# A change to a kernel

A Trainium2 kernel in raw Bass. Each change is traced through the code before it is run; then its result is given, and at the end why.

## The inputs

The reference program's inputs, by name, type and shape:

~~~text
x: float32 [128, 128, 256]
adj: float32 [128, 128, 128]
L0_gnn_W1: float32 [512, 256]
L0_gnn_b1: float32 [512]
L0_gnn_gamma: float32 [512]
L0_gnn_beta: float32 [512]
L0_gnn_W2: float32 [256, 512]
L0_gnn_b2: float32 [256]
L1_gnn_W: float32 [256, 256]
L1_gnn_a: float32 [512, 1]
L2_gnn_Wv: float32 [256, 256]
L2_gnn_bv: float32 [256]
L2_gnn_aw: float32 [512, 1]
L2_gnn_ab: float32 [1]
L2_gnn_Wk: float32 [3, 256, 256]
L2_gnn_bk: float32 [3, 256]
L3_gnn_W_qk: float32 [128, 256]
L3_gnn_W_v: float32 [256, 256]
~~~

## The kernel

This version passes the check below. Parts that the changes do not touch are left out, as marked.

~~~python
from contextlib import ExitStack
import concourse.bass as bass
from concourse import mybir
F32 = mybir.dt.float32
F32R = mybir.dt.float32r
ALU = mybir.AluOpType
ACT = mybir.ActivationFunctionType
AX_X = mybir.AxisListType.X
# ... lines 9 to 14 stand in the diff
P = 128
class Round:
    def __init__(self, i, groups, G, steady=False):
        self.i, self.G, self.total, self.steady = i, G, groups * G, steady
        def has(n):
            return steady or 0 <= n < groups
        self.has = lambda d: has(i + d)
        self.has_next, self.has_front, self.has_mid = has(i + 1), has(i), has(i - 1)
        self.has_late, self.has_tail = has(i - 2), has(i - 3)
    def _value(self, n, k):
        v = n * self.G + k
        if self.steady:
            return v
        return None if v <= 0 else min(v, self.total)
    def group(self, d, k):
# ... lines 30 to 36 left out
    def mid(self, k):
        return self._value(self.i - 1, k)
# ... lines 39 to 42 left out
    def loads(self, n):
        return (n + 1) * 16
def wait(eng, sem, value):
    if value is not None:
        eng.wait_ge(sem, value)
def gnn_stack(nc, x, adjT, w1T, w2T, cols, rows, l1_w, l2_wv, l2_wk, wvT, wqkT, out):
    N, C, D = x.shape
    DH = w1T.shape[1]
    KC = D // P
    HC = DH // P
    G = 4
# ... lines 54 to 56 left out
    ATT = wqkT.shape[1] // 2
    assert C == P and G * C == 512 and GROUPS > FIRST_STEADY + 1
# ... lines 59 to 61 left out
    for name, n in (("b2", D), ("a1", D), ("a2", D), ("aw1", D), ("aw2", D), ("bv", D), ("bk0", D), ("bk1", D),
# ... lines 63 to 66 left out
    with ExitStack() as ctx:
        def sb(name, *shape):
            return ctx.enter_context(nc.sbuf_tensor(name, [P, *shape], F32))
        def split(name, *shape):
            return [ctx.enter_context(nc.sbuf_tensor(f"{name}_{part}", [P, *shape], F32R)) for part in ("hi", "lo")]
        def sem(name):
            return ctx.enter_context(nc.semaphore(name))
        ps = ctx.enter_context(nc.psum_tensor("ps", [P, 8, 512], F32))
        ident = sb("ident", P)
        ones = sb("ones", P)
        mean_w = sb("mean_w", P)
# ... lines 78 to 90 left out
        adj_f = sb("adj_f", G, C)
        adj_m = sb("adj_m", G, C)
        adj_l = sb("adj_l", G, C)
        inc_T = sb("inc_T", G, C)
        cnt = sb("cnt", 2, G)
        binc_T = sb("binc_T", G, C + 1)
        pen = sb("pen", G, C)
# ... lines 98 to 105 left out
        s_sb = sb("s_sb", G, C)
        gt = sb("gt", G, C)
        nmr = sb("nmr", 2, G)
        yTs = split("yT", KC, G * C)
        hT = sb("hT", HC, G * C)
        hTs = split("hT", HC, G * C)
        sq = sb("sq", HC, G * C)
        hst = sb("hst", G)
        hmean = sb("hmean", 2, G)
        z = sb("z", G, D)
        x1 = sb("x1", G, D)
        h = sb("h", G, D)
        h1Ts = split("h1T", G, KC, C)
        wh12 = sb("wh12", G, 2)
        q = sb("q", G, C)
        qmax = sb("qmax", G)
        pT = sb("pT", G, C)
        unread = sb("unread", 6, G)
        zsum = sb("zsum", G)
        rz = sb("rz", G)
        wh = sb("wh", G, D)
        el = sb("el", G, D)
        x2 = sb("x2", G, D)
# ... lines 129 to 136 stand in the diff
        rsum = sb("rsum", 2, G)
        x3n = sb("x3n", G, D)
        x3 = sb("x3", G, D)
        h3Ts = split("h3T", G, KC, C)
        vqk = sb("vqk", G, D + 2 * ATT)
        qak = sb("qak", G, ATT)
        wrow = sb("wrow", G)
        wex = sb("wex", C)
        wsm = sb("wsm", 4)
        wn = sb("wn", G)
        wcol = sb("wcol", G)
        x4 = sb("x4", G, D)
        def stage(buffer, at, dims, *sizes):
            flat = buffer[:].rearrange("p a b -> p (a b)")
# ... lines 151 to 157 left out
        raw_l1 = stage(p10, 0, "c n", KC, D)
# ... lines 159 to 161 left out
        raw_rows = stage(p10, 4 * D, "n", 4 * D)[0:1]
        raw_bv = stage(el, 0, "n", D)[0:1]
        raw_bk = stage(el, D, "n", D)[0:3]
        bv_rep = stage(zb, 0, "n", D)
        scrap = stage(zb, D, "n", D)
        names = """
        x_loaded adj_f_loaded adj_m_loaded adj_l_loaded stored
        rows_loaded cols_loaded w1_loaded w2_loaded b2_loaded l1_loaded wv_loaded wk_loaded l3_loaded
        consts_made pool_zero rows_used table_loaded w1_ready w2_scaled w2_bias w2_mean w2_centred w2_hi w2_ready
        weights_hi weights_lo q_scaled a_spread aw_spread dotted cols_hi cols_ready
        counted inv_b binc_ready pen_ready x_read
        st0 ag0 h0_ready var0 rs0_ready xb_ready
        s_ready s_copied deg_a deg_b deg_ready rd_spread gt_ready nm0 nmr_ready filled res0_ready
        yT_ready yT_copied yT_lo u_ready hT_ready hT_hi hT_lo sq_step sq_half sq_done hsums_ready zr_ready hst_ready hm_a hvar_ready vare_h rsh_ready z_ready
# ... lines 176 to 189 stand in the diff
            return ps[:, BANK[name][k], :]
        def bank_pair(name, g):
            return ps[:, BANK[name][g // 2], (g % 2) * D:(g % 2 + 1) * D]
        def four(name):
            b = BANK[name]
            return ps[:, b[0]:b[3] + 1:b[1] - b[0]]
        def rounds(eng, body, first=None):
            if first:
                first(Round(-1, GROUPS, G))
            for i in range(FIRST_STEADY):
                body(Round(i, GROUPS, G))
            with eng.Fori(FIRST_STEADY, GROUPS - 1) as i:
# ... lines 202 to 207 stand in the diff
                return t[n * G:(n + 1) * G].rearrange("g p d -> p g d")
            return t[bass.ds(n * G, G)].rearrange("g p d -> p g d")
        @block.sync
        def _(sp):
            def chunked(w):
                return w.rearrange("(c p) n -> p c n", p=P)
            def row(name):
                a, n = R[name]
                return rows[:, a:a + n]
            sp.dma_start(adj_f[:], group(adjT, 0)).then_inc(S["adj_f_loaded"], 16)
            sp.dma_start(x_in[:], group(x, 0)).then_inc(S["x_loaded"], 16)
            sp.dma_start(cols_sb[:], cols).then_inc(S["cols_loaded"], 16)
            sp.dma_start(raw_w2, chunked(w2T)).then_inc(S["w2_loaded"], 16)
            sp.dma_start(raw_w1, chunked(w1T)).then_inc(S["w1_loaded"], 16)
            sp.dma_start(b2m1[:], row("b2").broadcast_to((P, D))).then_inc(S["b2_loaded"], 16)
            sp.dma_start(raw_rows, rows[:, R["a1"][0]:R["a1"][0] + 4 * D]).then_inc(S["rows_loaded"], 16)
            sp.dma_start(raw_bv, row("bv")).then_inc(S["rows_loaded"], 16)
            for k in range(3):
                sp.dma_start(raw_bk[k:k + 1], row(f"bk{k}")).then_inc(S["rows_loaded"], 16)
            sp.dma_start(c0[:, 1:2], row("ab").broadcast_to((P, 1))).then_inc(S["rows_loaded"], 16)
            sp.dma_start(raw_l1, chunked(l1_w)).then_inc(S["l1_loaded"], 16)
            sp.dma_start(raw_wv, chunked(l2_wv)).then_inc(S["wv_loaded"], 16)
            for k in range(3):
                sp.dma_start(raw_wk[:, k], chunked(l2_wk[2 - k])).then_inc(S["wk_loaded"], 16)
            sp.dma_start(raw_l3[:, :, 0:D], chunked(wvT)).then_inc(S["l3_loaded"], 16)
            sp.dma_start(raw_l3[:, :, D:], chunked(wqkT)).then_inc(S["l3_loaded"], 16)
            def body(r):
                if r.has_next:
                    if r.steady or r.i >= 0:
                        wait(sp, S["pen_ready"], r.front(G))
                        wait(sp, S["binc_ready"], r.front(G))
                        sp.dma_start(adj_f[:], group(adjT, r.i + 1)).then_inc(S["adj_f_loaded"], 16)
                        wait(sp, S["h0_ready"], r.front(G))
                        wait(sp, S["xb_ready"], r.front(G))
                        sp.dma_start(x_in[:], group(x, r.i + 1)).then_inc(S["x_loaded"], 16)
                if r.has_tail:
# ... lines 244 to 249 stand in the diff
                    sp.wait_ge(S["adj_l_loaded"], r.loads(r.i - 1))
                if r.has_front:
                    sp.dma_start(adj_m[:], group(adjT, r.i)).then_inc(S["adj_m_loaded"], 16)
            rounds(sp, body)
            sp.wait_ge(S["stored"], 16 * GROUPS)
        @block.tensor
        def _(pe):
            def product(dst, lhsT, rhs, chunks):
                for c in range(chunks):
                    last = pe.matmul(dst, lhsT(c), rhs(c), start=(c == 0), stop=(c == chunks - 1))
                return last
            def split_product(dst, lhsT, rhs, chunks, late, *lo_ready):
                high_passes(dst, lhsT, rhs, chunks, late)
                for sem_, value in lo_ready:
# ... lines 264 to 269 left out
            def low_pass(dst, lhsT, rhs, chunks, late):
                for c in range(chunks):
                    last = pe.matmul(dst, lhsT(1 - late, c), rhs(late, c), start=False, stop=(c == chunks - 1))
                return last
            def row_sum(dst, col, rhs):
                product(dst, lambda c: col(c).broadcast_to((P, P)), rhs, HC).then_inc(S["w2_bias"], 1)
# ... lines 276 to 296 left out
            def next_s(r, b):
# ... lines 298 to 303 left out
                for g in (2 * b, 2 * b + 1):
                    pe.wait_ge(S["binc_ready"], r.next(g + 1))
                    product(bank("s", b)[:, (g % 2) * (C + 1):(g % 2 + 1) * (C + 1)],
                            lambda c: inc_T[:, g, :], lambda c: binc_T[:, g, :], 1).then_inc(S["s_ready"], 1)
            def spread(dst, col):
                return pe.transpose(dst, col.broadcast_to((P, P)), ident[:])
            def next_d(r):
# ... lines 311 to 314 left out
                for g in range(G):
                    last = spread(bank("d")[:, g * C:(g + 1) * C], deg[:, 2, g:g + 1])
                last.then_inc(S["rd_spread"], G)
            def next_y(r, c):
# ... lines 319 to 325 left out
                for g in range(G):
                    pe.wait_ge(S["h0_ready"], r.next(g + 1))
                    last = product(bank("y", c)[:, g * C:(g + 1) * C], lambda k: h0[:, g, c * P:(c + 1) * P],
                                   lambda k: gt[:, g, :], 1)
                last.then_inc(S["yT_ready"], 2)
            def front_w1(r, hc):
# ... lines 332 to 346 left out
                split_product(bank("u", hc), lambda a, c: w1s[a][:, c, hc * P:(hc + 1) * P],
                              lambda b, c: yTs[b][:, c, :], KC,
                              1, (S["yT_lo"], r.front(G))).then_inc(S["u_ready"], 1)
            def late_h3(r, b):
# ... lines 351 to 354 left out
                elif b == 1:
                    wait(pe, S["zb_ready"], r.mid(G))
# ... lines 357 to 359 left out
            def mid_h2(r, b):
# ... lines 361 to 368 left out
                transposes(S["h2_ready"], r.mid, "h2", S["h2T_ready"], b)
            def front_h1(r, b):
                if b == 0:
                    wait(pe, S["wcol_ready"], r.tail(G))
                    if not r.has_tail:
# ... lines 374 to 383 left out
            def transposes(h_ready, value, name, ready, b):
                for g in (2 * b, 2 * b + 1):
                    pe.wait_ge(h_ready, value(g + 1))
                    for c in range(KC):
                        last = pe.transpose(bank(name, b)[:, ((g % 2) * KC + c) * P:((g % 2) * KC + c + 1) * P],
                                            h[:, g, c * P:(c + 1) * P], ident[:])
                    last.then_inc(ready, 1)
            def mid_p2(r, g):
# ... lines 392 to 394 left out
                pe.wait_ge(S["h2T_copied"], r.mid(2 * (g // 2) + 2))
                if g == 0:
                    wait(pe, S["h2T_lo"], r.mid(2))
                elif g == 1:
                    wait(pe, S["x2_ready"], r.mid(G))
                elif g == 2:
                    wait(pe, S["qak_ready"], r.tail(G))
                    if not r.has_tail:
# ... lines 403 to 405 left out
                split_product(bank("p2", g)[:, 0:D + 2], lambda a, c: h2Ts[a][:, g, c, :],
                              lambda b, c: wl2s[b][:, c, K2:K2 + D + 2], KC,
                              0, (S["h2T_lo"], r.mid(2 * (g // 2) + 2))).then_inc(S["p2_ready"], 1)
            def mid_p10(r, g):
                if not r.steady and r.i == 1:
                    pe.wait_ge(S["weights_lo"], 4)
                    pe.wait_ge(S["cols_ready"], 5)
                if g == 0:
                    wait(pe, S["yT_lo"], r.front(G))
                    if not r.has_front:
                        wait(pe, S["vqk_copied"], r.tail(G))
                elif g == 1:
                    wait(pe, S["p2_copied"], r.mid(3))
                elif g == 2:
                    wait(pe, S["p2_copied"], r.mid(G))
                elif g == 3:
                    wait(pe, S["x1_ready"], r.front(2))
                    if not r.has_front:
                        wait(pe, S["p10_copied"], r.mid(2))
                pe.wait_ge(S["h2T_copied"], r.mid(2 * (g // 2) + 2))
# ... lines 426 to 437 stand in the diff
            def front_w2(r, g):
                if not r.steady and r.i == 0:
                    pe.wait_ge(S["w2_ready"], 3)
                if g == 0:
                    wait(pe, S["wex_ready"], r.tail(G))
                    if not r.has_tail:
                        wait(pe, S["x2_ready"], r.mid(2))
                elif g == 1:
                    wait(pe, S["hT_ready"], r.front(G))
                elif g == 2:
                    wait(pe, S["h2T_lo"], r.mid(G))
                    if not r.has_mid:
                        wait(pe, S["hT_hi"], r.front(3))
                elif g == 3:
                    wait(pe, S["p2_copied"], r.mid(1))
# ... lines 453 to 459 left out
            def front_sums(r, g):
                pe.wait_ge(S["sq_done"], r.front(G))
                product(bank("z", g)[:, D + 2:D + 3], lambda c: sq[:, 0, g * C:(g + 1) * C],
                        lambda c: mean_w[:, 0:1], 1).then_inc(S["hsums_ready"], 1)
            def mid_ap(r, g):
                pe.wait_ge(S["al_ready"], r.mid(G))
                pe.wait_ge(S["p2_copied"], r.mid(g + 1))
# ... lines 467 to 478 left out
                elif g == 3:
                    wait(pe, S["z_ready"], r.front(3))
                    if not r.has_front:
                        wait(pe, S["h2T_lo"], r.mid(G))
                product(bank("ap", g)[:, 0:D + 1], lambda c: alT[:, g, :], lambda c: p2[:, g, :],
                        1).then_inc(S["ap_ready"], 1)
            def late_vqk(r, g):
                if not r.steady and r.i == 2:
                    pe.wait_ge(S["weights_lo"], 5)
                if g == 0:
                    wait(pe, S["z_ready"], r.front(G))
                    if not r.has_front:
                        wait(pe, S["p2_copied"], r.mid(1))
# ... lines 492 to 509 left out
            def front_c2(r, g):
                if g == 0:
                    wait(pe, S["p10_copied"], r.mid(2))
                elif g == 2:
                    wait(pe, S["h3T_lo"], r.late(G))
                    if not r.has_late:
                        wait(pe, S["zb_ready"], r.mid(G))
# ... lines 517 to 555 left out
            def front_b1(r):
# ... lines 557 to 562 left out
                for g in range(G):
                    last = spread(bank("b1")[:, g * C:(g + 1) * C], wh12[:, g, 0:1])
                last.then_inc(S["b1_spread"], G)
            def front_att(r, g):
# ... lines 567 to 572 left out
                product(bank_pair("att", g), lambda c: pT[:, g, :],
                        lambda c: wh[:, g, :], 1).then_inc(S["att_ready"], 1)
            def late_ak(r):
                pe.wait_ge(S["vqk_copied"], r.late(G))
                pe.wait_ge(S["adj_l_loaded"], r.loads(r.i - 2))
# ... lines 578 to 580 left out
                for g in range(G):
                    last = product(bank("ak")[:, g * ATT:(g + 1) * ATT], lambda c: adj_l[:, g, :],
                                   lambda c: vqk[:, g, D + ATT:D + 2 * ATT], 1)
                last.then_inc(S["ak_ready"], G)
            def tail_row(r):
# ... lines 586 to 589 left out
                pe.transpose(bank("row")[0:G, 0:C], wrow[:], ident[:]).then_inc(S["wT_ready"], G)
            def tail_turn(r):
                pe.wait_ge(S["wn_ready"], r.tail(G))
                wait(pe, S["p10_copied"], r.mid(3))
                if not r.has_mid:
                    wait(pe, S["vqk_copied"], r.tail(G))
                pe.transpose(bank("turn")[:, 0:G], wex[0:G, :], ident[0:G, 0:G]).then_inc(S["wback_ready"], G)
            def body(r):
# ... lines 598 to 602 left out
                if r.has_mid:
                    mid_h2(r, 0)
                    mid_h2(r, 1)
                    mid_p10(r, 0)
                if r.has_tail:
                    tail_row(r)
                if r.has_mid:
                    mid_p2(r, 0)
                    mid_p2(r, 1)
                    mid_p2(r, 2)
                    mid_p2(r, 3)
                if r.has_front:
                    front_w2(r, 2)
                if not r.steady and r.i == 0:
                    second_rows(r)
# ... lines 618 to 625 stand in the diff
                    front_w2_low(r, 0)
                    front_w2_low(r, 1)
                    front_w2_low(r, 2)
                    front_sums(r, 0)
                    front_sums(r, 1)
                    front_sums(r, 2)
                    front_w2_low(r, 3)
                    front_sums(r, 3)
                if r.has_mid:
                    mid_p10(r, 1)
                if r.has_late:
                    late_h3(r, 0)
                if r.has_mid:
# ... lines 639 to 650 stand in the diff
                    front_c2(r, 0)
                    front_c2(r, 1)
                if r.has_late:
                    late_vqk(r, 0)
                if r.has_front:
                    front_c2(r, 2)
                    front_c2(r, 3)
                if r.has_mid:
                    mid_p10(r, 3)
                if r.has_late:
                    late_vqk(r, 1)
                if r.has_next:
                    next_s(r, 0)
                if r.has_mid:
# ... lines 665 to 709 left out
        def _(act):
            def scaled(dst, src, scale):
                return act.activation(dst, src, ACT.Copy, scale=scale)
# ... lines 713 to 722 left out
            def copy_u(r, hc):
                act.wait_ge(S["u_ready"], r.front(hc + 1))
                kinds = [(hT, "hT_ready"), (hTs[0], "hT_hi")]
                for dst, ready in kinds[::-1] if hc == HC - 1 else kinds:
                    act.activation(dst[:, hc, :], bank("u", hc), ACT.Relu,
                                   bias=cols_sb[:, 0, hc:hc + 1]).then_inc(S[ready], 1)
            def tail_exp(r):
                act.wait_ge(S["wmax_ready"], r.tail(G))
                act.activation(wex[0:G, :], bank("row")[0:G, 0:C], ACT.Exp, bias=wsm[0:G, 0:1],
                               accum_out=wsm[0:G, 1:2]).then_inc(S["wex_ready"], G)
            def copy_h2T(r, b):
                act.wait_ge(S["h2T_ready"], r.mid(2 * b + 2))
                act.activation(h2Ts[0][:, 2 * b:2 * b + 2], bank("h2", b), ACT.Relu).then_inc(S["h2T_copied"], 2)
            def copy_h1T(r, b):
                act.wait_ge(S["h1T_ready"], r.front(2 * b + 2))
                act.activation(h1Ts[0][:, 2 * b:2 * b + 2], bank("h1", b), ACT.Relu).then_inc(S["h1T_copied"], 2)
            def weigh(r, b):
                act.wait_ge(S["wcol_ready"], r.tail(G))
                if r.steady or r.i > 3:
                    act.wait_ge(S["stored"], r.loads(r.i - 4))
                for g in (2 * b, 2 * b + 1):
                    scaled(x4[:, g, :], vqk[:, g, 0:D], wcol[:, g:g + 1]).then_inc(S["vw_ready"], 1)
# ... lines 745 to 759 stand in the diff
                act.activation(x3[:], x3n[:], ACT.Copy).then_inc(S["x3_moved"], G)
            def norm_x(r, b):
                act.wait_ge(S["nmr_ready"], r.next(G))
                wait(act, S["res0_ready"], r.front(G))
                for g in (2 * b, 2 * b + 1):
                    act.activation(h0[:, g, :], x_in[:, g, :], ACT.Relu, bias=nmr[:, 1, g:g + 1],
                                   scale=rs[:, 0, g:g + 1]).then_inc(S["h0_ready"], 1)
            def copy_s(r, b):
                act.wait_ge(S["s_ready"], r.next(2 * b + 2))
                act.activation(s_sb[:, 2 * b:2 * b + 2, :],
                               bank("s", b)[:, 0:2 * (C + 1)].rearrange("p (g c) -> p g c", g=2)[:, :, 0:C],
                               ACT.Copy).then_inc(S["s_copied"], 2)
            def relu_p0(r):
                act.wait_ge(S["vb_ready"], r.mid(G))
                act.activation(p0, p0, ACT.Relu).then_inc(S["relu_ready"], G)
# ... lines 775 to 778 left out
            def softmax(r, b):
                act.wait_ge(S["lr_ready"], r.front(2 * b + 2))
                for g in (2 * b, 2 * b + 1):
                    act.activation(pT[:, g, :], pT[:, g, :], ACT.Exp, bias=qmax[:, g:g + 1],
                                   accum_out=zsum[:, g:g + 1]).then_inc(S["pT_ready"], 1)
            def elu_exp(r, b):
                act.wait_ge(S["ea_ready"], r.front(2 * b + 2))
                act.activation(bank("att", b), bank("att", b), ACT.Exp).then_inc(S["el_ready"], 2)
            def copy_h3T(r, b):
                act.wait_ge(S["h3T_ready"], r.late(2 * b + 2))
                act.activation(h3Ts[0][:, 2 * b:2 * b + 2], bank("h3", b), ACT.Relu).then_inc(S["h3T_copied"], 2)
# ... lines 790 to 792 left out
            def copy_p10(r, g):
                wait(act, S["x3_ready"], r.late(G))
                act.wait_ge(S["rs2_ready"], r.mid(G))
                act.wait_ge(S["p10_ready"], r.mid(g + 1))
                scaled(p10[:, g, :], bank("p10", g), rs[:, 2, g:g + 1]).then_inc(S["p10_copied"], 1)
            def body(r):
# ... lines 799 to 803 left out
                    copy_h2T(r, 0)
                if r.has_front:
                    copy_u(r, 3)
                if r.has_mid:
                    copy_h2T(r, 1)
                    copy_p10(r, 0)
                if r.has_tail:
                    tail_exp(r)
                if r.has_front:
                    square(r, 0)
                    square(r, 1)
                if not r.steady and r.i == 0:
                    wide_hi()
                if r.has_mid:
                    copy_p2(r, 0)
# ... lines 819 to 830 stand in the diff
                if r.has_tail:
                    weigh(r, 0)
                    weigh(r, 1)
                if r.has_late:
                    copy_vqk(r, 0)
                if r.has_mid:
                    copy_p10(r, 3)
                if r.has_next:
                    copy_s(r, 0)
                if r.has_late:
                    copy_vqk(r, 1)
                if r.has_front:
                    copy_h1T(r, 0)
                if r.has_next:
                    copy_s(r, 1)
# ... lines 846 to 891 left out
            act.activation(c0[:, 5:6], ones[:, 0:1], ACT.Exp).then_inc(S["table_loaded"], 1)
# ... lines 893 to 903 left out
        def _(pool):
            def rsqrt(layer, src, ready, value, mid, done):
                pool.wait_ge(ready, value)
                pool.tensor_scalar(var_e[:, layer, :], src, 0.0, EPS_LN, ALU.max, ALU.add).then_inc(mid, G)
# ... lines 908 to 914 left out
            def add_squares(r, k):
                pool.wait_ge(S["sq_step"], r.front(2 * k + 2))
                pool.tensor_tensor(sq[:, 2 * k, :], sq[:, 2 * k, :], sq[:, 2 * k + 1, :],
                                   ALU.add).then_inc(S["sq_half"], G // 2)
            def join_squares(r):
                pool.wait_ge(S["sq_half"], r.front(G))
                pool.tensor_tensor(sq[:, 0, :], sq[:, 0, :], sq[:, 2, :], ALU.add).then_inc(S["sq_done"], G)
            def add_x4(r, b):
                s = slice(2 * b, 2 * b + 2)
                pool.wait_ge(S["vw_ready"], r.tail(2 * b + 2))
                pool.tensor_tensor(x4[:, s], x4[:, s], x3[:, s], ALU.add).then_inc(S["x4_ready"], 2)
            def shift_x(r):
                pool.tensor_scalar(nmr[:, 0, :], mv[:, 0, :, 0], -1.0, None, ALU.mult).then_inc(S["nm0"], G)
                pool.wait_ge(S["rs0_ready"], r.next(G))
# ... lines 929 to 934 stand in the diff
                pool.tensor_tensor(alT[:], zb[:], adj_m[:], ALU.mult).then_inc(S["al_ready"], G)
            def add_xb(r, b):
                s = slice(2 * b, 2 * b + 2)
                pool.wait_ge(S["x_loaded"], r.loads(r.i + 1))
                pool.tensor_tensor(xb[:, s], x_in[:, s], b2m1[:].rearrange("p (a d) -> p a d", a=1)
                                   .broadcast_to((P, 2, D)), ALU.add).then_inc(S["xb_ready"], 2)
            def add_x3(r, b):
                s = slice(2 * b, 2 * b + 2)
                wait(pool, S["h3_ready"], r.late(G))
                wait(pool, S["x3_moved"], r.late(G))
                pool.wait_ge(S["relu_ready"], r.mid(G))
                pool.tensor_tensor(x3n[:, s], p0[:, s], x2[:, s], ALU.add).then_inc(S["x3_ready"], 2)
            def add_res0(r, b):
                s = slice(2 * b, 2 * b + 2)
                pool.wait_ge(S["h0_ready"], r.front(2 * b + 2))
                pool.wait_ge(S["xb_ready"], r.front(2 * b + 2))
                pool.tensor_tensor(res0[:, s], xb[:, s], h0[:, s], ALU.add).then_inc(S["res0_ready"], 2)
            def add_bias(r, b):
                s = slice(2 * b, 2 * b + 2)
                pool.wait_ge(S["p10_copied"], r.mid(2 * b + 2))
                pool.tensor_tensor(p0[:, s, :], p0[:, s, :], bk[:].rearrange("p (a d) -> p a d", a=1)
                                   .broadcast_to((P, 2, D)), ALU.add).then_inc(S["p0b_ready"], 2)
            def constants():
# ... lines 958 to 960 left out
                pool.affine_select(ident[:], ident[:], [[-1, P]], ALU.not_equal, 1.0, base=0,
# ... lines 962 to 964 left out
                pool.memset(p2[:, :, D:D + 1], 1.0).then_inc(S["consts_made"], 1)
                pool.wait_ge(S["consts_made"], 5)
            def bias_row():
                pool.wait_ge(S["b2_loaded"], 16)
                pool.tensor_scalar(b2m1[:], b2m1[:], -1.0, None, ALU.add).then_inc(S["rows_used"], 1)
# ... lines 970 to 979 left out
            def body(r):
                if r.has_front:
                    front_lo(r, 0)
                    front_lo(r, 1)
                if r.has_front and (r.steady or r.i > 0):
                    front_lo(r, 2)
                if r.has_mid:
                    rsqrt(2, mv[:, 2, :, 1], S["ag2"], r.mid(G), S["var2"], S["rs2_ready"])
                if r.has_front and (r.steady or r.i > 0):
                    front_lo(r, 3)
                if r.has_front:
                    add_res0(r, 0)
                    add_squares(r, 0)
                    add_res0(r, 1)
# ... lines 994 to 999 stand in the diff
                if not r.steady and r.i == 0:
                    wide_lows()
                if r.has_late:
                    rsqrt(3, mv[:, 3, :, 1], S["ag3"], r.late(G), S["var3"], S["rs3_ready"])
                if r.has_next:
                    rsqrt(0, mv[:, 0, :, 1], S["ag0"], r.next(G), S["var0"], S["rs0_ready"])
                    add_xb(r, 0)
                    shift_x(r)
                if r.has_tail:
                    add_x4(r, 0)
                if r.has_mid:
                    add_bias(r, 0)
                if r.has_tail:
                    add_x4(r, 1)
# ... lines 1014 to 1032 left out
        def _(dve):
# ... lines 1034 to 1041 left out
            def first_scale():
                dve.wait_ge(S["cols_loaded"], 16)
                dve.wait_ge(S["w2_loaded"], 16)
                for c in range(HC):
                    dve.tensor_scalar(w2c[:, c, :], raw_w2[:, c, :], cols_sb[:, 1, c:c + 1], None,
                                      ALU.mult).then_inc(S["w2_scaled"], 1)
# ... lines 1048 to 1063 left out
            def dot(dst, a, b):
                dve.tensor_tensor_reduce(scrap, a, b, 1.0, 0.0, ALU.mult, ALU.add, dst).then_inc(S["dotted"], 1)
# ... lines 1066 to 1073 left out
            def second_dots():
# ... lines 1075 to 1090 left out
                dve.tensor_tensor(c0[:, 2:3], c0[:, 2:3], c0[:, 1:2], ALU.add).then_inc(S["cols_hi"], 1)
# ... lines 1092 to 1096 left out
                dve.tensor_tensor(c0[:, 3:4], c0[:, 3:4], c0[:, 2:3], ALU.add).then_inc(S["cols_ready"], 1)
# ... lines 1098 to 1121 left out
            def centred(layer, src, dst, value, st, ag, done, before=None):
                def tail(g):
                    dve.wait_ge(ag, value(g + 1))
                    dve.tensor_scalar(dst[:, g, :], src[:, g, :], mv[:, layer, g, 0:1], None, ALU.subtract, ALU.add,
                                      accum_out=unread[:, layer, g:g + 1]).then_inc(done, 1)
                moments(layer, src, value, st, ag, before, tail)
            def next_count(r):
                dve.wait_ge(S["adj_f_loaded"], r.loads(r.i + 1))
                for g in range(G):
                    dve.tensor_scalar(inc_T[:, g, :], adj_f[:, g, :], 0.0, EMPTY, ALU.not_equal, ALU.add,
                                      accum_out=cnt[:, 0, g:g + 1]).then_inc(S["counted"], 1)
                dve.tensor_reduce(binc_T[:, :, C:C + 1], adj_f[:, :, 0:1], AX_X, ALU.max).then_inc(S["x_read"], G)
# ... lines 1134 to 1136 left out
            def next_binc(r):
                dve.wait_ge(S["inv_b"], r.next(G))
                dve.wait_ge(S["x_read"], r.next(G))
                for g in range(G):
                    dve.tensor_scalar(binc_T[:, g, 0:C], inc_T[:, g, :], cnt[:, 1, g:g + 1], None, ALU.mult, ALU.add,
                                      accum_out=unread[:, 0, g:g + 1]).then_inc(S["binc_ready"], 1)
            def next_moments(r):
                dve.wait_ge(S["x_loaded"], r.loads(r.i + 1))
                moments(0, x_in, r.next, S["st0"], S["ag0"])
            def front_penalty(r):
                dve.wait_ge(S["adj_f_loaded"], r.loads(r.i))
                dve.tensor_scalar(pen[:], adj_f[:], 0.5, NEG_INF, ALU.is_le, ALU.mult).then_inc(S["pen_ready"], G)
            def degrees():
                b = BANK["s"]
                return (ps[:, b[0]:b[1] + 1:b[1] - b[0], 0:2 * (C + 1)]
                        .rearrange("p b (g c) -> p b g c", g=2)[:, :, :, C])
# ... lines 1153 to 1159 left out
            def degree_masked(r):
                dve.wait_ge(S["deg_b"], r.next(G))
                dve.scalar_tensor_tensor(deg[:, 2, :].rearrange("p (b g) -> p b g", b=2), degrees(), 0.0,
                                         deg[:, 1, :].rearrange("p (b g) -> p b g", b=2), ALU.is_gt,
                                         ALU.mult).then_inc(S["deg_ready"], G)
            def next_gt(r):
                dve.wait_ge(S["s_copied"], r.next(G))
                dve.wait_ge(S["rd_spread"], r.next(G))
                dve.tensor_tensor(gt[:], bank("d").rearrange("p (g c) -> p g c", g=G), s_sb[:],
                                  ALU.mult).then_inc(S["gt_ready"], G)
            def elu_low(r, b):
                s = slice(2 * b, 2 * b + 2)
                dve.wait_ge(S["att_ready"], r.mid(2 * b + 2))
                dve.scalar_tensor_tensor(el[:, s, :], bank("att", b).rearrange("p (g d) -> p g d", g=2), 0.0,
                                         x1[:, s, :], ALU.max, ALU.add).then_inc(S["ea_ready"], 2)
            def elu_high(r, b):
                s = slice(2 * b, 2 * b + 2)
                wait(dve, S["x3_ready"], r.late(G))
                dve.wait_ge(S["el_ready"], r.mid(2 * b + 2))
                dve.scalar_tensor_tensor(x2[:, s, :], bank("att", b).rearrange("p (g d) -> p g d", g=2), 1.0,
                                         el[:, s, :], ALU.min, ALU.add).then_inc(S["x2_ready"], 2)
            def mid_columns(r):
                dve.wait_ge(S["rs2_ready"], r.mid(G))
                dve.wait_ge(S["p2_ready"], r.mid(G))
                dve.tensor_tensor(sij[:], four("p2")[:, :, D:D + 2], rs[:, 2, :].rearrange("p (g a) -> p g a", a=1)
                                  .broadcast_to((P, G, 2)), ALU.mult).then_inc(S["sij_ready"], G)
                dve.wait_ge(S["sij_ready"], r.mid(G))
                dve.tensor_scalar(sjc[:, 0, :], sij[:, :, 0], c0[:, 3:4], None, ALU.add, ALU.add,
# ... lines 1188 to 1199 stand in the diff
                dve.wait_ge(S["rsum_a"], r.mid(G))
                dve.reciprocal(rsum[:, 1, :], rsum[:, 0, :]).then_inc(S["rsum_ready"], G)
            def mid_z1(r, g):
                dve.wait_ge(S["rsum_ready"], r.mid(G))
                dve.wait_ge(S["p10_copied"], r.mid(g + 1))
                dve.scalar_tensor_tensor(p1[:, g, :], bank("ap", g)[:, 0:D], rsum[:, 1, g:g + 1], p1[:, g, :], ALU.mult,
                                         ALU.add).then_inc(S["z1_ready"], 1)
            def front_variance(r):
                dve.wait_ge(S["hsums_ready"], r.front(G))
                dve.wait_ge(S["zr_ready"], r.front(G))
                dve.tensor_copy(hst[:], four("z")[:, :, D]).then_inc(S["hst_ready"], G)
                dve.wait_ge(S["hst_ready"], r.front(G))
                dve.tensor_tensor(hmean[:, 0, :], four("z")[:, :, D], hst[:], ALU.mult).then_inc(S["hm_a"], G)
                dve.wait_ge(S["hm_a"], r.front(G))
                dve.tensor_tensor(hmean[:, 1, :], four("z")[:, :, D + 2], hmean[:, 0, :],
                                  ALU.subtract).then_inc(S["hvar_ready"], G)
            def front_z(r, b):
                dve.wait_ge(S["rsh_ready"], r.front(G))
                for g in (2 * b, 2 * b + 1):
                    dve.scalar_tensor_tensor(z[:, g, :], bank("z", g)[:, 0:D],
                                             rs[:, 4, g:g + 1], bw[:], ALU.mult, ALU.add).then_inc(S["z_ready"], 1)
            def front_ln1(r):
                wait(dve, S["h3T_ready"], r.late(G))
                def residual(g):
                    if g % 2 == 0:
                        dve.wait_ge(S["res0_ready"], r.front(g + 2))
                        dve.wait_ge(S["c2_ready"], r.front(g + 2))
                        dve.tensor_tensor(x1[:, g:g + 2, :], bank("c2", g // 2).rearrange("p (g d) -> p g d", g=2),
                                          res0[:, g:g + 2, :], ALU.add).then_inc(S["x1_ready"], 2)
                        dve.wait_ge(S["x1_ready"], r.front(g + 2))
                centred(1, x1, h, r.front, S["st1"], S["ag1"], S["h1_ready"], residual)
            def mid_vb(r, b):
                for g in (2 * b, 2 * b + 1):
                    dve.wait_ge(S["p0b_ready"], r.mid(2 * (g // 2) + 2))
                    dve.wait_ge(S["az_ready"], r.mid(2 * (g // 2) + 2))
                    dve.scalar_tensor_tensor(p0[:, g, :], bank_pair("az", g),
                                             rsum[:, 1, g:g + 1], p0[:, g, :], ALU.mult,
                                             ALU.add).then_inc(S["vb_ready"], 1)
            def front_logits(r, b):
                dve.wait_ge(S["b1_spread"], r.front(G))
                dve.wait_ge(S["wh12_ready"], r.front(G))
                for g in (2 * b, 2 * b + 1):
                    dve.scalar_tensor_tensor(q[:, g, :], bank("b1")[:, g * C:(g + 1) * C], wh12[:, g, 1:2], pen[:, g, :],
                                             ALU.add, ALU.add).then_inc(S["q_ready"], 1)
            def front_leaky(r, b):
                s = slice(2 * b, 2 * b + 2)
                dve.wait_ge(S["q_ready"], r.front(2 * b + 2))
                dve.scalar_tensor_tensor(pT[:, s, :], q[:, s, :], SLOPE, q[:, s, :], ALU.mult,
# ... lines 1248 to 1252 left out
            def front_columns(r):
                dve.wait_ge(S["rs1_ready"], r.front(G))
                dve.wait_ge(S["wh_ready"], r.front(G))
                dve.tensor_tensor(wh12[:], four("wh")[:, :, D:D + 2], rs[:, 1, :].rearrange("p (g a) -> p g a", a=1)
                                  .broadcast_to((P, G, 2)), ALU.mult).then_inc(S["wh12_ready"], G)
# ... lines 1258 to 1261 left out
            def front_scale(r, b):
                dve.wait_ge(S["rz_ready"], r.front(2 * b + 2))
                for g in (2 * b, 2 * b + 1):
                    dve.tensor_scalar(pT[:, g, :], pT[:, g, :], rz[:, g:g + 1], None, ALU.mult, ALU.add,
                                      accum_out=unread[:, 5, g:g + 1]).then_inc(S["pT_scaled"], 1)
            def tail_weights(r):
                dve.wait_ge(S["ak_ready"], r.tail(G))
                dve.tensor_tensor(qak[:], bank("ak")[:, 0:G * ATT].rearrange("p (g d) -> p g d", g=G),
                                  vqk[:, :, D:D + ATT], ALU.mult).then_inc(S["qak_ready"], G)
            def tail_sum(r):
                dve.wait_ge(S["qak_ready"], r.tail(G))
                dve.tensor_reduce(wrow[:], qak[:], AX_X, ALU.add).then_inc(S["w_ready"], G)
            def tail_max(r):
                dve.wait_ge(S["wT_ready"], r.tail(G))
                dve.tensor_reduce(wsm[0:G, 0:1], bank("row")[0:G, 0:C], AX_X, ALU.max,
# ... lines 1277 to 1283 left out
            def mid_low(r, b):
                dve.wait_ge(S["h2T_copied"], r.mid(2 * b + 2))
                low_of_relu(h2Ts, pair(b), bank("h2", b).rearrange(SPLIT_PAIR, c=KC, g=2)).then_inc(S["h2T_lo"], 2)
# ... lines 1287 to 1289 left out
            def tail_norm(r):
# ... lines 1291 to 1293 left out
                dve.tensor_scalar(wex[0:G, :], wex[0:G, :], wsm[0:G, 2:3], None, ALU.mult, ALU.add,
                                  accum_out=wsm[0:G, 3:4]).then_inc(S["wn_ready"], G)
            def mid_ln2(r):
                dve.wait_ge(S["x2_ready"], r.mid(G))
                dve.wait_ge(S["h1T_ready"], r.mid(G))
                centred(2, x2, h, r.mid, S["st2"], S["ag2"], S["h2_ready"])
            def late_ln3(r):
                dve.wait_ge(S["x3_ready"], r.late(G))
                wait(dve, S["h2T_ready"], r.mid(G))
# ... lines 1303 to 1306 left out
            def body(r):
# ... lines 1308 to 1317 left out
                if r.has_tail:
# ... lines 1319 to 1322 left out
                    mid_ln2(r)
                    mid_low(r, 0)
                if r.has_tail:
                    tail_sum(r)
                if r.has_front:
                    front_penalty(r)
                if r.has_tail:
                    tail_max(r)
                if r.has_mid:
                    mid_low(r, 1)
                if r.has_next:
                    next_count(r)
                if r.has_mid:
                    mid_columns(r)
                if r.has_next:
# ... lines 1338 to 1345 stand in the diff
                    front_variance(r)
                if r.has_tail:
                    tail_norm(r)
                if r.has_next:
                    next_inverse(r)
                    next_binc(r)
                if r.has_late:
                    late_low(r, 0)
                if r.has_front:
                    front_z(r, 0)
                    front_z(r, 1)
                if r.has_tail:
                    tail_out(r)
                if r.has_late:
                    late_low(r, 1)
# ... lines 1361 to 1415 left out
def kernel(**inputs):
# ... lines 1417 to 1421 left out
    def column(v):
        return v.reshape(-1, P).T
# ... lines 1424 to 1439 left out
    for name, v in laid_out.items():
        v = _np.ascontiguousarray(v)
        arrays[f"in_{name}"] = v
        args.append(nc.dram_tensor(f"in_{name}", v.shape, _mybir.dt.from_np(v.dtype), kind="ExternalInput").ap())
    args.append(nc.dram_tensor("out_x", a["x"].shape, _mybir.dt.float32, kind="ExternalOutput").ap())
# ... lines 1445 to 1447 left out
~~~

## The check

Each version is built for the chip and then run in the instruction-level simulator with its race detector on. The run must end, and the outputs must be finite and agree with the reference within bounds. A version can fail by a data race, a semaphore race, a deadlock, NaN or inf, wrong values, a read of memory that it has not written, or a refusal by the build. The simulator fills memory that was never written with NaN and refuses most reads of bytes that still belong to an earlier tile.

## Change 1, to the kernel above

~~~diff
--- before.py
+++ after.py
@@ -9,6 +9,7 @@
 EPS_LN = 1e-5
 EPS_SUM = 1e-12
 SLOPE = 0.2
+STEEP = 1.0 / SLOPE - 1.0
 NEG_INF = -9.0e15
 TINY = 1.2e-38
 EMPTY = 1e-30
@@ -129,8 +130,9 @@
         h2Ts = split("h2T", G, KC, C)
         p2 = sb("p2", G, D + 1)
         sij = sb("sij", G, 2)
-        sjc = sb("sjc", 2, G)
+        sjc = sb("sjc", 3, G)
         zb = sb("zb", G, C)
+        ze = sb("ze", G, C)
         alT = sb("alT", G, C)
         p10 = sb("p10", G, 2 * D)
         p1, p0 = p10[:, :, 0:D], p10[:, :, D:2 * D]
@@ -176,14 +178,14 @@
         c2_ready x1_ready st1 ag1 h1_ready var1 rs1_ready
         h1T_ready h1T_copied h1T_lo wh_ready wh_kept wh12_ready b1_spread q_ready lz lr_ready pT_ready rz_ready pT_scaled
         att_ready el_ready ea_ready x2_ready
-        st2 ag2 h2_ready var2 rs2_ready h2T_ready h2T_copied h2T_lo p2_ready p2_copied sij_ready sjc_a sjc_ready b2_spread zb_ready zb5_ready eb_ready al_ready
+        st2 ag2 h2_ready var2 rs2_ready h2T_ready h2T_copied h2T_lo p2_ready p2_copied sij_ready sjc_a sjc_b sjc_ready si_stored b2_spread zb_ready zb5_ready eb_ready al_ready
         p10_ready p10_copied ap_ready rsum_a rsum_ready z1_ready p0b_ready az_ready vb_ready relu_ready x3_ready x3_moved
         st3 ag3 h3_ready var3 rs3_ready h3T_ready h3T_copied h3T_lo vqk_ready vqk_copied ak_ready qak_ready w_ready
         wT_ready wmax_ready wex_ready wz_ready wn_ready wback_ready wcol_ready vw_ready x4_ready
         """.split()
         S = {n: sem(n) for n in names}
         BANK = {"u": (0, 4, 3, 2), "y": (0, 7), "s": (4, 5), "d": (0,), "c2": (6, 5), "h1": (7, 1), "wh": (2, 3, 4,
-                5), "b1": (6,), "att": (1, 5), "h2": (4, 3), "p2": (4, 5, 6, 7), "p10": (7, 6, 7, 6), "b2": (5,),
+                5), "b1": (6,), "att": (1, 5), "h2": (4, 3), "p2": (4, 5, 6, 7), "p10": (7, 6, 7, 6),
                 "z": (1, 2, 3, 4), "ap": (0, 1, 2, 3), "az": (0, 3), "h3": (0, 5), "vqk": (4, 1, 6, 7), "ak": (6,),
                 "row": (1,), "turn": (7,)}
         def bank(name, k=0):
@@ -202,6 +204,7 @@
                 body(Round(i, GROUPS, G, steady=True))
             for i in range(GROUPS - 1, GROUPS + 3):
                 body(Round(i, GROUPS, G))
+        si_row = nc.dram_tensor("si_row", [G, C, 1], F32).ap()
         block = ctx.enter_context(nc.Block())
         def group(t, n):
             if isinstance(n, int):
@@ -244,6 +247,11 @@
                     wait(sp, S["x4_ready"], r.tail(G))
                     sp.dma_start(group(out, r.i - 3), x4[:]).then_inc(S["stored"], 16)
                 if r.has_mid:
+                    sp.wait_ge(S["sij_ready"], r.mid(G))
+                    sp.dma_start(si_row.rearrange("g c a -> c g a"), sij[:, :, 1:2],
+                                 allow_slow_non_contiguous=True).then_inc(S["si_stored"], 16)
+                    sp.wait_ge(S["si_stored"], r.loads(r.i - 1))
+                    sp.dma_start(zb[:], si_row.rearrange("g c a -> a g c").broadcast_to((P, G, C))).then_inc(S["b2_spread"], 16)
                     wait(sp, S["al_ready"], r.mid(G))
                     wait(sp, S["ak_ready"], r.late(G))
                     sp.dma_start(adj_l[:], adj_m[:]).then_inc(S["adj_l_loaded"], 16)
@@ -426,12 +434,6 @@
                 split_product(bank("p10", g), lambda a, c: h2Ts[a][:, g, c, :],
                               lambda b, c: wl2s[b][:, c, K1:K1 + 2 * D], KC,
                               0, (S["h2T_lo"], r.mid(2 * (g // 2) + 2))).then_inc(S["p10_ready"], 1)
-            def mid_b2(r):
-                pe.wait_ge(S["sij_ready"], r.mid(G))
-                wait(pe, S["p2_copied"], r.mid(2))
-                for g in range(G):
-                    last = spread(bank("b2")[:, g * C:(g + 1) * C], sij[:, g, 1:2])
-                last.then_inc(S["b2_spread"], G)
             def z_product(g):
                 return (bank("z", g)[:, 0:D + 2], lambda a, c: hTs[a][:, c, g * C:(g + 1) * C],
                         lambda b, c: w2s[b][:, c, :], HC, 0)
@@ -618,8 +620,6 @@
                     first_weights(r)
                 if r.has_front:
                     front_w2(r, 0)
-                if r.has_mid:
-                    mid_b2(r)
                 if r.has_front:
                     front_w2(r, 3)
                     front_w2(r, 1)
@@ -639,12 +639,11 @@
                     mid_p10(r, 2)
                 if r.has_late:
                     late_h3(r, 1)
+                if r.has_tail:
+                    tail_turn(r)
                 if r.has_mid:
                     mid_ap(r, 0)
                     mid_ap(r, 1)
-                if r.has_tail:
-                    tail_turn(r)
-                if r.has_mid:
                     mid_ap(r, 2)
                     mid_ap(r, 3)
                 if r.has_front:
@@ -745,15 +744,17 @@
             def copy_p2(r, g):
                 act.wait_ge(S["sij_ready"], r.mid(G))
                 scaled(p2[:, g, 0:D], bank("p2", g)[:, 0:D], rs[:, 2, g:g + 1]).then_inc(S["p2_copied"], 1)
-            def exp_edges(r, b):
+            def relu_edges(r):
                 act.wait_ge(S["sjc_ready"], r.mid(G))
-                act.wait_ge(S["b2_spread"], r.mid(G))
-                for g in (2 * b, 2 * b + 1):
-                    act.activation(zb[:, g, :], bank("b2")[:, g * C:(g + 1) * C], ACT.Exp, bias=sjc[:, 1, g:g + 1],
-                                   scale=SLOPE).then_inc(S["zb5_ready"], 1)
-                for g in (2 * b, 2 * b + 1):
-                    act.activation(bank("b2")[:, g * C:(g + 1) * C], bank("b2")[:, g * C:(g + 1) * C], ACT.Exp,
-                                   bias=sjc[:, 0, g:g + 1]).then_inc(S["eb_ready"], 1)
+                act.wait_ge(S["b2_spread"], r.loads(r.i - 1))
+                for g in range(G):
+                    act.activation(ze[:, g, :], zb[:, g, :], ACT.Relu, bias=sjc[:, 2, g:g + 1],
+                                   scale=STEEP).then_inc(S["eb_ready"], 1)
+            def exp_edges(r):
+                act.wait_ge(S["zb5_ready"], r.mid(G))
+                for g in range(G):
+                    act.activation(zb[:, g, :], zb[:, g, :], ACT.Exp, bias=sjc[:, 1, g:g + 1],
+                                   scale=SLOPE).then_inc(S["zb_ready"], 1)
             def keep_x3(r):
                 wait(act, S["x4_ready"], r.tail(G))
                 act.wait_ge(S["x3_ready"], r.late(G))
@@ -819,12 +820,12 @@
                     copy_p2(r, 1)
                     copy_p2(r, 2)
                     copy_p2(r, 3)
-                    exp_edges(r, 0)
-                    exp_edges(r, 1)
                 if r.has_late:
                     copy_h3T(r, 0)
                 if r.has_mid:
+                    relu_edges(r)
                     copy_p10(r, 1)
+                    exp_edges(r)
                     copy_p10(r, 2)
                 if r.has_late:
                     copy_h3T(r, 1)
@@ -929,6 +930,9 @@
                 pool.wait_ge(S["nm0"], r.next(G))
                 pool.tensor_tensor(nmr[:, 1, :], nmr[:, 0, :], rs[:, 0, :],
                                    ALU.mult).then_inc(S["nmr_ready"], G)
+            def add_edges(r):
+                pool.wait_ge(S["eb_ready"], r.mid(G))
+                pool.tensor_tensor(zb[:], zb[:], ze[:], ALU.add).then_inc(S["zb5_ready"], G)
             def mask_edges(r):
                 pool.wait_ge(S["adj_m_loaded"], r.loads(r.i - 1))
                 pool.wait_ge(S["zb_ready"], r.mid(G))
@@ -994,6 +998,7 @@
                     add_squares(r, 1)
                     join_squares(r)
                 if r.has_mid:
+                    add_edges(r)
                     mask_edges(r)
                 if r.has_front:
                     rsqrt(4, hmean[:, 1, :], S["hvar_ready"], r.front(G), S["vare_h"], S["rsh_ready"])
@@ -1188,12 +1193,9 @@
                                   accum_out=unread[:, 4, 0:1]).then_inc(S["sjc_a"], G)
                 dve.wait_ge(S["sjc_a"], r.mid(G))
                 dve.tensor_scalar(sjc[:, 1, :], sjc[:, 0, :], SLOPE, None, ALU.mult, ALU.add,
-                                  accum_out=unread[:, 4, 1:2]).then_inc(S["sjc_ready"], G)
-            def mid_edges(r):
-                dve.wait_ge(S["zb5_ready"], r.mid(G))
-                dve.wait_ge(S["eb_ready"], r.mid(G))
-                dve.tensor_tensor(zb[:], bank("b2").rearrange("p (g c) -> p g c", g=G), zb[:],
-                                  ALU.max).then_inc(S["zb_ready"], G)
+                                  accum_out=unread[:, 4, 1:2]).then_inc(S["sjc_b"], G)
+                dve.tensor_scalar(sjc[:, 2, :], sjc[:, 0, :], STEEP, None, ALU.mult, ALU.add,
+                                  accum_out=unread[:, 4, 2:3]).then_inc(S["sjc_ready"], G)
             def z1_scale(r):
                 dve.wait_ge(S["ap_ready"], r.mid(G))
                 dve.tensor_scalar(rsum[:, 0, :], four("ap")[:, :, D], EPS_SUM, None, ALU.add).then_inc(S["rsum_a"], G)
@@ -1338,8 +1340,6 @@
                     next_moments(r)
                 if r.has_late:
                     late_ln3(r)
-                if r.has_mid:
-                    mid_edges(r)
                 if not r.steady and r.i == 0:
                     second_dots()
                 if r.has_front:
~~~

### Trace

1. The diff in order:
   - Constant STEEP = 1/0.2 - 1 = 4.
   - `sjc` grows from 2 to 3 rows, and a new SBUF buffer `ze` [P,4,128] is added (2 KiB per partition).
   - Semaphores `sjc_b` and `si_stored` are added. The `"b2"` entry (bank 5) leaves BANK.
   - A DRAM tensor `si_row` [G,C,1] is added.
   - SP stores `sij[:, :, 1:2]` to `si_row`, then loads it broadcast into `zb`, counting `b2_spread` by 16.
   - PE `mid_b2` and its call are removed. `tail_turn` moves ahead of `mid_ap(0)`.
   - ACT gets `relu_edges` (`zb` to `ze`, `eb_ready`) and a new `exp_edges` (`zb` in place, `zb_ready`), both placed after `copy_h3T(r, 0)`.
   - Pool gets `add_edges` (`zb += ze`, `zb5_ready`) before `mask_edges`.
   - DVE gets a third `sjc` row and loses `mid_edges`.

2. Arithmetic. With v = si + sj, `zb` holds si and `ze` = relu(4·si + 4·sj) = 4·relu(v). After the add, exp(0.2·(si + 4·relu(v)) + 0.2·sj) = exp(0.2v + 0.8·relu(v)). That is exp(v) for positive v and exp(0.2v) for negative v, equal to the former max of two exponentials. The values agree.

3. Shapes and legality. The store source `sij[:, :, 1:2]` is [128,4,1], and `si_row` rearranged is [C,G,1]. The load source [1,G,C] broadcasts to [128,4,128], the shape of `zb`. The Trainium skill (DMA page) says that a source may repeat and that a DMA depending on another needs a wait on its full count. `sp.wait_ge(S["si_stored"], r.loads(r.i - 1))` asks 16 at i=1 and 32 at i=2, which are the full counts. Pool touches only `zb` and `ze` in SBUF, no PSUM. The operands stand.

4. Does the first DMA into `zb` hit setup data, since `bv_rep` and `scrap` alias it? The first DMA is at i=1, behind `sij_ready` >= 4. DVE issues `mid_columns` of round 1 after `second_dots` of round 0 in its own stream, so the printed scrap writes are earlier. Some readers of `bv_rep` stand in left-out lines; nothing printed conflicts.

5. Can `zb`, `si_row`, `sij` or `ze` be overwritten early in the next trip? At i=1 SP waits `al_ready` >= 4 before copying `adj_l`. That count follows `mask_edges`, which follows `zb_ready`, `zb5_ready`, `eb_ready` and `b2_spread`. So the i=2 DMAs into `si_row` and `zb` are behind every previous reader. DVE's rewrite of `sij` and `sjc` waits `p2_ready` of the next trip, and PE issues that product after `mid_ap`, which waited for `al_ready`. The same chain covers `ze`, through `sjc_ready`. These reuses close.

6. Bank 5 after `mid_b2` is gone. `late_h3(r, 1)` still waits `zb_ready` mid(G). That count now comes from ACT after `copy_p2`, so ACT's reading of p2 bank 5 is finished. DVE's p2 reads sit before `sjc_ready`, which `relu_edges` waits for. No uncovered reader appears in the printed lines.

7. Does PE's wait in `late_h3(r, 1)` create a cycle with ACT's new position? ACT needs `h3T_ready` from `late_h3(r, 0)` for `copy_h3T(r, 0)`, then `p10_ready` mid(2) from `mid_p10(r, 1)`. Both are issued by PE before `late_h3(r, 1)`. DVE supplies `sjc_ready` before `late_ln3`. That part is acyclic. The moved `tail_turn` needs `p10_copied` mid(3), from `copy_p10(r, 2)`, whose product PE issues earlier; no cycle is added by that wait either.

8. Now SP's own order, since it has become a producer of `zb` inside the round. In the body the tail block comes first:
   `wait(sp, S["x4_ready"], r.tail(G))`, then the store of `x4`, and only then under `has_mid` the `sij` store and the `zb` load. Which round produces that `x4_ready` count?

9. The producer is Pool `add_x4`: `.then_inc(S["x4_ready"], 2)`, twice under `has_tail`. The group stored is `r.i - 3`.
   - i=1 and i=2: `has_tail` = has(-2), has(-1), both false. SP does not wait and the edge chain runs.
   - i=3: `has_tail` = has(0) is true, and the tail value is 0·4 + 4 = 4. No earlier round ran `add_x4`, so the semaphore is 0 and both halves of round 3's `add_x4` are required. (The body of `tail` is in a left-out line; the stored group, the `has_tail` definition and the need for `x4` of that group fix the value.)

10. Pool's order in round 3: `add_res0`, `add_squares`, `join_squares`, then `add_edges(r)`, `mask_edges(r)`, `rsqrt(4)`, `rsqrt(3)`, `rsqrt(0)`, `add_xb(r, 0)`, `shift_x`, and only then `add_x4(r, 0)`, `add_bias`, `add_x4(r, 1)`. `add_edges` starts with `pool.wait_ge(S["eb_ready"], r.mid(G))`, mid = (3-1)·4 + 4 = 12. After rounds 1 and 2 `eb_ready` is 8.

11. The missing 4 come from ACT `relu_edges` in round 3, which waits `b2_spread` >= loads(2) = 48. Rounds 1 and 2 gave 32. The last 16 come from SP's round-3 load of `zb`, which stands behind SP's `x4_ready` >= 4.

12. The cycle is SP (`x4_ready`) → Pool `add_x4`, behind `add_edges` (`eb_ready`) → ACT `relu_edges` (`b2_spread`) → SP's DMA behind the same `x4_ready` wait. Could another queue issue the DMA or the x4 add? `b2_spread` is incremented only by the new SP line now that `mid_b2` is gone, and printed `x4_ready` increments are only in `add_x4`. A second link joins it: `add_x4` needs `vw_ready` from `weigh`, which ACT issues after `relu_edges`. In the passing version SP's later work there was only `adj_l` and `adj_m`, and the edges came from PE, ACT and DVE, so the x4 wait blocked nothing that Pool needed before `add_x4`.

13. Does the schedule matter? Each queue issues in program order, and a blocked wait holds everything after it, so timing cannot open the loop. The steady form has the same order, with tail and mid both present, so the stop comes at round 3 whether it is unrolled or in the loop. No printed race or wrong value comes before it. The remaining risk of an earlier failure is a builder objection to the column DMA, which carries `allow_slow_non_contiguous=True`. The forecast is that the run stops in round 3, with SP, Pool and ACT waiting on each other.

Verdict before the run: it deadlocks (chance of passing: 3 in 100).

### Result

The version deadlocked.

~~~text
DeadlockException: Deadlock detected!
simulate(): machine quiescent with 13 timeline(s) still parked — deadlock:
  Core 0: ACT waits for SP, SP waits for PL, PL waits for ACT.
  The program has branches, so an instruction said to be still to come may never run.
  Core 0: ACT is stuck at I-3061 (Activation, kernel.py:751): b2_spread (Sem212) is 32 and must be >= 48. SP I-118 (DMACopy, kernel.py:254) would add 16, but comes 2 instructions after I-114, where SP is stuck; 3 more instructions would add to it.
  Core 0: SP is stuck at I-114 (DMACopy, kernel.py:248): x4_ready (Sem250) is 0 and must be >= 4. PL I-3821 (TensorTensor, kernel.py:926) would add 2, but comes 22 instructions after I-3797, where PL 
~~~

## Trying a fix

Step 12 found this cycle: the message's SP is the `x4_ready` wait of step 9 (0, needs 4), ACT the `b2_spread` wait of step 11 (32, needs 48). The message is cut while naming Pool's place, which step 10 supplies. The edge transfers must precede the tail block.

~~~diff
--- before.py
+++ after.py
@@ -244,7 +244,4 @@
                         wait(sp, S["xb_ready"], r.front(G))
                         sp.dma_start(x_in[:], group(x, r.i + 1)).then_inc(S["x_loaded"], 16)
-                if r.has_tail:
-                    wait(sp, S["x4_ready"], r.tail(G))
-                    sp.dma_start(group(out, r.i - 3), x4[:]).then_inc(S["stored"], 16)
                 if r.has_mid:
                     sp.wait_ge(S["sij_ready"], r.mid(G))
@@ -253,4 +250,8 @@
                     sp.wait_ge(S["si_stored"], r.loads(r.i - 1))
                     sp.dma_start(zb[:], si_row.rearrange("g c a -> a g c").broadcast_to((P, G, C))).then_inc(S["b2_spread"], 16)
+                if r.has_tail:
+                    wait(sp, S["x4_ready"], r.tail(G))
+                    sp.dma_start(group(out, r.i - 3), x4[:]).then_inc(S["stored"], 16)
+                if r.has_mid:
                     wait(sp, S["al_ready"], r.mid(G))
                     wait(sp, S["ak_ready"], r.late(G))
~~~

With `sij_ready` and the `zb` load first, ACT and Pool can finish the edges before SP asks for `x4_ready`. The loads that `next_count` needs still precede both, and `weigh` asks only for the previous round's `stored`. Counts and buffers are unchanged. The remaining risk is the moved `tail_turn`, or a left-out wait, in the first round with a tail, which the stop had hidden. A pass is likely. Chance of passing: 85 in 100.

The patched version passed the check.

The pass confirms that moving the edge transfers above the tail block cures the fault; the patched version was not run on a chip. The patch puts the store of `x4` behind nothing new: `add_x4` already stood behind `add_edges`, which needs the `zb` load. The cause's "must precede the tail block" holds only while SP keeps both jobs; another queue for the transfers could also break the cycle. The moved `tail_turn` stood in this run too, but was not tested alone.

## Why change 1 failed

The deciding rule is that a blocked wait holds every later instruction of its queue; the message shows it for SP and Pool. Before the change the edges reached Pool from PE, ACT and DVE, so SP's wait for `x4` held nothing that `add_x4` needed. The Trainium skill's page on debugging hangs names unsatisfiable semaphore waits as a cause of hangs, so a chip would hang too (not run).

The trace in hindsight. The trace's forecast was right, and steps 8 to 12 reached it by the reported cause. Steps 10 and 11 decided it. Step 8 has one false phrase, "In the body the tail block comes first": the `if r.has_next:` block precedes it. The tail block does precede the edge DMAs, which is what matters. Step 9 rested on the left-out body of `tail`; the message's "must be >= 4" settles it. Step 4 left the readers of `bv_rep` open, and the patched version's pass reports no conflict there. The runs settle step 13's doubt about the column DMA: the build accepted it. The pass also supports the algebra of step 2 within the check's bounds, and step 7's finding that the moved `tail_turn` adds no cycle.

To carry over. When a queue becomes a producer inside a round, check every wait that stands above the new instruction on that queue, from the first round in which that wait is active. Ask whether the wait's producer needs the new instruction, or stands on its own queue behind something that needs it, directly or through other queues.
